# A change to a kernel

A Trainium2 kernel in raw Bass for eight cores. Each change is traced through the code before it is run; then its result is given, and at the end why.

## The inputs

From the reference program:

~~~python
kernel_name = 'mk_xattn_seq_d2_seqx_r8_94ce6d'
~~~

The reference program's inputs, by name, type and shape, before any split over the cores:

~~~text
x: float32 [4, 256, 256]
ctx_2048: float32 [4, 256, 256]
mask_BxS2_bf1: bool [4, 256]
L0_xattn_Wq: float32 [256, 256]
L0_xattn_Wk: float32 [256, 256]
L0_xattn_Wv: float32 [256, 256]
L0_xattn_Wo: float32 [256, 256]
L0_xattn_ln_gamma: float32 [256]
L0_xattn_ln_beta: float32 [256]
L0_xattn_gate: float32 [1]
L1_xattn_ln1_scale: float32 [256]
L1_xattn_ln1_offset: float32 [256]
L1_xattn_wq1: float32 [256, 2048]
L1_xattn_bq1: float32 [2048]
L1_xattn_wk1: float32 [256, 2048]
L1_xattn_bk1: float32 [2048]
L1_xattn_wv1: float32 [256, 2048]
L1_xattn_bv1: float32 [2048]
L1_xattn_wo1: float32 [2048, 256]
L1_xattn_bo1: float32 [256]
L1_xattn_bias_k1: float32 [1, 1, 16, 128]
L1_xattn_bias_v1: float32 [1, 1, 16, 128]
L1_xattn_ln2_scale: float32 [256]
L1_xattn_ln2_offset: float32 [256]
L1_xattn_wq2: float32 [256, 2048]
L1_xattn_bq2: float32 [2048]
L1_xattn_wk2: float32 [256, 2048]
L1_xattn_bk2: float32 [2048]
L1_xattn_wv2: float32 [256, 2048]
L1_xattn_bv2: float32 [2048]
L1_xattn_wo2: float32 [2048, 256]
L1_xattn_bo2: float32 [256]
L1_xattn_bias_k2: float32 [1, 1, 16, 128]
L1_xattn_bias_v2: float32 [1, 1, 16, 128]
L1_xattn_ln_mlp_scale: float32 [256]
L1_xattn_ln_mlp_offset: float32 [256]
L1_xattn_w_fc1: float32 [256, 1024]
L1_xattn_b_fc1: float32 [1024]
L1_xattn_w_fc2: float32 [1024, 256]
L1_xattn_b_fc2: float32 [256]
~~~

## The kernel

This version passes the check below. Parts that the changes do not touch are left out, as marked.

~~~python
from contextlib import ExitStack
import numpy as np
import concourse.bass as bass
from concourse import mybir
from concourse.alu_op_type import AluOpType as ALU
ACT = mybir.ActivationFunctionType
F32 = mybir.dt.float32
F32R = mybir.dt.float32r
U8 = mybir.dt.uint8
AX_X = mybir.AxisListType.X
P = 128
CORES = 8
BATCH, SEQ, HID = 4, 256, 256
QH = BATCH * SEQ // CORES // P
assert QH == 1
KT = HID // P
TT = SEQ // P
HEADS = 16
EPS = 1e-5
HD0 = HID // HEADS
SLOT0 = 32
HT0 = P // HD0
G0_PAIR = SLOT0 // HD0
HG0 = P // SLOT0
NG0 = HEADS // HG0
SCALE0 = float(HD0) ** -0.5
LAYERS = 2
HD = 128
SCALE = float(HD) ** -0.5
QUAD = 4
QW = QUAD * HD
QUADS = LAYERS * HEADS // QUAD
LQ = HEADS // QUAD
PAIRS = LAYERS * HEADS // 2
LP = HEADS // 2
TOK = SEQ + 1
KW = SEQ + 2
FF = 1024
FT = FF // P
WARM_UP = 10
VSLOTS = 4
PT_SLOTS = 4
WSLOTS = 2
COPIES = 8
W2_AT, W2_PARTS = 10, 4
C_LN = 0
NORMS = 4
C_GATE = C_LN + NORMS * 2 * KT
C_B1 = C_GATE + 1
C_OWN = C_B1 + FT
C_FIRST = C_OWN + G0_PAIR
C_BQ = C_FIRST
C_BK = C_BQ + LAYERS * HEADS
C_BIASK = C_BK + LAYERS * HEADS
C_BIASV = C_BIASK + LAYERS * HEADS
C_END = C_BIASV + LAYERS * HEADS
G0 = HEADS // 2
V, K, Q, A = "V", "K", "Q", "A"
GATED_FILL = {1: [(K, 0)], 2: [(K, 1)], 3: [(V, 0, 0)], 4: [(V, 0, 1)], 5: [(V, 1, 0)], 6: [(V, 1, 1)], 7: [(K, 2)],
              8: [(K, 3)], 9: [(V, 2, 0)]}
END_FILL = [
    {"transposes": [], "values": [(V, 2, 1)], "output": [(V, 3, 0), (V, 3, 1)], "norm": [(K, 4)], "queries": [(K, 5)]},
    {"transposes": [(K, 10)], "values": [(V, 5, 1)], "output": [(V, 6, 0), (K, 11)], "norm": [(K, 12)],
     "queries": [(K, 13)]},
]
STEP_FILL = {
    0: [(K, 6)], 1: [(K, 7)], 2: [(K, 8)], 3: [], 4: [(K, 9)], 5: [(V, 4, 0)], 6: [(V, 4, 1)], 7: [(V, 5, 0)],
    8: [(V, 6, 1)], 9: [], 10: [], 11: [], 12: [(K, 14)], 13: [(K, 15)], 14: [(V, 7, 0)], 15: [(V, 7, 1)],
}
BETA_AT = {2: -6, 3: -5, 4: 0, 5: 1, 6: 7, 7: 9}
GATED_AT = -(G0 + 3)
ACT_HI = {-12: [(K, 0, 0), (K, 0, 1)], -10: [(V, 0, 0), (V, 0, 1)], -9: [(V, 1, 0)], -8: [(V, 1, 1)],
          -7: [(K, 1, 0), (K, 1, 1)], -6: [(V, 2, 0), (V, 2, 1)], -5: [(K, 2, 0), (K, 2, 1)],
          -4: [(V, 3, 0)], -3: [(V, 3, 1)], -1: [(K, 3, 0), (K, 3, 1)],
          0: [(K, 4, 0), (K, 4, 1)], 1: [(V, 4, 0)], 2: [(V, 4, 1)], 3: [(V, 5, 0), (V, 5, 1)],
          4: [(K, 5, 0), (K, 5, 1)], 5: [(K, 6, 0), (K, 6, 1)], 6: [(V, 6, 0), (V, 6, 1)],
          8: [(K, 7, 0)], 9: [(K, 7, 1)], 10: [(V, 7, 0)], 11: [(V, 7, 1)]}
POOL_LO = {-12: [(K, 0, 0)], -10: [(V, 0, 0), (V, 0, 1)], -9: [(V, 1, 0)],
           -8: [(V, 1, 1)], -7: [(K, 1, 0), (K, 1, 1)], -6: [(V, 2, 0), (V, 2, 1)],
           -5: [(K, 2, 0), (K, 2, 1)], -4: [(V, 3, 0)], -3: [(V, 3, 1)], -1: [(K, 3, 0), (K, 3, 1)],
           0: [(K, 4, 0), (K, 4, 1)], 1: [(V, 4, 0)], 2: [(V, 4, 1)], 3: [(V, 5, 0), (V, 5, 1)],
           4: [(K, 5, 0), (K, 5, 1)], 5: [(K, 6, 0), (K, 6, 1)], 6: [(V, 6, 0), (V, 6, 1)],
           8: [(K, 7, 0)], 9: [(K, 7, 1)], 10: [(V, 7, 0)], 11: [(V, 7, 1)]}
def projection_order():
    order = ["Q0", "LN0", "K0"]
    for k in range(G0 + 2):
        order += GATED_FILL.get(k, [])
    for l in range(LAYERS):
        first, end = l * LP, END_FILL[l]
        order += end["transposes"] + end["values"] + end["output"] + end["norm"]
        order += [(Q, first)] + end["queries"] + [(Q, first + 1)]
        for p in range(first, first + LP):
            order += STEP_FILL[p]
            if p + 2 < first + LP:
                order.append((Q, p + 2))
    order += [(A, PAIRS - 1)] + [("F", i) for i in range(FT // 2)]
    return order
RING = projection_order()
RING_AT = {item: i for i, item in enumerate(RING)}
RING_BANKS = 3
def build_program(nc, x_rows, x_t, ctx_rows, ctx_t, mask_rows, cols, ident_in, w0q, w0k, w0v, w0o,
                  wv, wk, wq, wo, bv_rows, out_rows, w1, w2, out):
    with ExitStack() as ctx:
        def sb(name, shape, dt=F32, on=ctx):
            return on.enter_context(nc.sbuf_tensor(name, shape, dt))
        def sem(name):
            return ctx.enter_context(nc.semaphore(name))
        sc = ctx.enter_context(nc.psum_tensor("sc", [P, 2, 512], F32))
        pt_ps = ctx.enter_context(nc.psum_tensor("pt_ps", [P, 512], F32))
        a_ps = ctx.enter_context(nc.psum_tensor("a_ps", [P, 512], F32))
        o_ps = ctx.enter_context(nc.psum_tensor("o_ps", [P, 512], F32))
        ring = [ctx.enter_context(nc.psum_tensor(f"ring{i}", [P, 512], F32)) for i in range(RING_BANKS)]
        def ring_bank(item):
            return ring[RING_AT[item] % RING_BANKS]
        prm = sb("prm", [P, C_END])
        ident = sb("ident", [P, P])
        x = sb("x", [P, HID])
        xb = sb("xb", [P, HID])
        xn = sb("xn", [P, HID])
        zero, eps = sb("zero", [P, P]), sb("eps", [P, 1])
        hT = sb("hT", [P, KT, P])
        rows_b = sb("rows_b", [P, LAYERS + 1, HID])
        ln_st, ln_mv = sb("ln_st", [P, TT, 6]), sb("ln_mv", [P, TT, 2])
        ln_sd, ln_rstd = sb("ln_sd", [P, TT]), sb("ln_rstd", [P, TT])
        ctxH, ctxL = sb("ctxH", [P, KT, SEQ], F32R), sb("ctxL", [P, KT, SEQ], F32R)
        unread = sb("unread", [P, 2 * NORMS])
        told = sb("told", [P, 2])
        nb, sm, rs = sb("nb", [P, 2, 2]), sb("sm", [P, 2, 2]), sb("rs", [P, 2, 2])
        pr = sb("pr", [P, 2, 2, KW])
        pt = sb("pt", [P, PT_SLOTS, 512])
        wv_raw, wk_raw, wq_raw = [sb(n, [P, 2, KT * QW]) for n in ("wv_raw", "wk_raw", "wq_raw")]
        wo_raw = sb("wo_raw", [P, 2, QUAD * HID])
        wvH, wvL = sb("wvH", [P, WSLOTS, KT, QW], F32R), sb("wvL", [P, WSLOTS, KT, QW], F32R)
        wkH, wkL = sb("wkH", [P, WSLOTS, KT, QW], F32R), sb("wkL", [P, WSLOTS, KT, QW], F32R)
        woH, woL = sb("woH", [P, 2, QUAD, HID], F32R), sb("woL", [P, 2, QUAD, HID], F32R)
        bv_s, beta_s = sb("bv_s", [QUADS, 2, QW]), sb("beta_s", [QUADS, QW])
        beta = sb("beta", [P, 2, QW])
        beta_rows = nc.dram_tensor("beta_rows", (QUADS, COPIES, QW), F32).ap()
        kb_d = sb("kb_d", [P, LAYERS * HEADS])
        kb_s = sb("kb_s", [P, LAYERS * HEADS])
        kbH, kbL = sb("kbH", [P, LAYERS * HEADS], F32R), sb("kbL", [P, LAYERS * HEADS], F32R)
        qH, qL = sb("qH", [P, 2, 2, P], F32R), sb("qL", [P, 2, 2, P], F32R)
        kH, kL = sb("kH", [P, VSLOTS, QUAD, KW], F32R), sb("kL", [P, VSLOTS, QUAD, KW], F32R)
        v = sb("v", [P, VSLOTS, TT, QW])
        a_last = sb("a_last", [P, 2, P])
        aH, aL = sb("aH", [P, 2, 2, P], F32R), sb("aL", [P, 2, 2, P], F32R)
        gated = ctx.enter_context(ExitStack())
        rows_in = gated.enter_context(ExitStack())
        c_rows, c_n = sb("c_rows", [P, TT, HID], F32, rows_in), sb("c_n", [P, TT, HID], F32, rows_in)
        rows_in.close()
        s0 = sb("s0", [P, 2, 2, SEQ], F32, gated)
        xt = sb("xt", [P, KT, P], F32, gated)
        anT = sb("anT", [P, KT, SEQ], F32, gated)
        w0q_s, w0k_s, w0v_s = [sb(n, [P, KT, HID], F32, gated) for n in ("w0q_s", "w0k_s", "w0v_s")]
        w0o_s = sb("w0o_s", [P, NG0, HID], F32, gated)
        q0mH, q0mL = [sb(n, [P, G0_PAIR, KT * P], F32R, gated) for n in ("q0mH", "q0mL")]
        k0H, k0L = [sb(n, [P, KT, SEQ], F32R, gated) for n in ("k0H", "k0L")]
        v0p = sb("v0p", [P, TT, HEADS, SLOT0], F32, gated)
        mask8, maskb = sb("mask8", [P, SEQ], U8, gated), sb("maskb", [P, SEQ], F32, gated)
        a0 = sb("a0", [P, NG0, P], F32, gated)
        gated.close()
        w1_s = sb("w1_s", [P, KT, FF])
        w2_s, w2H, w2L = sb("w2_s", [P, FT, HID]), sb("w2H", [P, FT, HID], F32R), sb("w2L", [P, FT, HID], F32R)
        gel = wq_raw[:, 0].rearrange("p (f q) -> p f q", q=P)
        gelH, gelL = [t[:, 0].rearrange("p k (f q) -> p (k f) q", q=P) for t in (wvH, wvL)]
        res = sb("res", [P, HID])
        d_w0q, d_first, d_prm, d_w0k, d_w0v, d_w0o = [
            sem("d_" + n) for n in ("w0q", "first", "prm", "w0k", "w0v", "w0o")]
        d_crows = [sem(f"d_crows{t}") for t in range(TT)]
        c_dev, c_rs = sem("c_dev"), sem("c_rs")
        d_mask, d_x, d_rows, d_w1, d_w2, d_out = [
            sem("d_" + n) for n in ("mask", "x", "rows", "w1", "w2", "out")]
        ident_in_place, c_tr, x_tr, x_cp = [sem(n) for n in ("ident_in_place", "c_tr", "x_tr", "x_cp")]
        d_wv, d_wk, d_wq, d_beta = [[sem(f"d_{n}{i}") for i in range(2)] for n in ("wv", "wk", "wq", "beta")]
        d_bv, d_rows_out, d_wk_first = sem("d_bv"), sem("d_rows_out"), sem("d_wk_first")
        d_wo = [[sem(f"d_wo{i}{h}") for h in range(2)] for i in range(2)]
        c_hi, c_lo = sem("c_hi"), sem("c_lo")
        wv_hi, wv_lo, wk_hi, wk_lo = [
            [sem(f"{n}{i}") for i in range(WSLOTS)] for n in ("wv_hi", "wv_lo", "wk_hi", "wk_lo")]
        wo_hi, wo_lo = sem("wo_hi"), sem("wo_lo")
        beta_done, kb_diff, kb_scaled, kb_hi, kb_lo, kb_in = [
            sem(n) for n in ("beta_done", "kb_diff", "kb_scaled", "kb_hi", "kb_lo", "kb_in")]
        ln_stat, ln_agg, ln_dev, ln_rs, ln_xn, ln_tr, ln_aff = [
            sem(n) for n in ("ln_stat", "ln_agg", "ln_dev", "ln_rs", "ln_xn", "ln_tr", "ln_aff")]
        consts, last_aff = sem("consts"), sem("last_aff")
        q0_mm, q0m_hi, q0m_lo, k0_mm, k0_hi, k0_lo, v0_mm, v0_zero, v0_cp = [
            sem(n) for n in ("q0_mm", "q0m_hi", "q0m_lo", "k0_mm", "k0_hi", "k0_lo",
                             "v0_mm", "v0_zero", "v0_cp")]
        mask_s, mask_ready, gate_t, a0_cp, o0_mm = [
            sem(n) for n in ("mask_s", "mask_ready", "gate_t", "a0_cp", "o0_mm")]
        s_mm, s_max, s_exp, s_rs, s_norm, t_mm, pt_cp, pv_mm = [
            sem(n) for n in ("s_mm", "s_max", "s_exp", "s_rs", "s_norm", "t_mm", "pt_cp", "pv_mm")]
        a_hi, a_lo, o_mm, x_add, xb_add = [sem(n) for n in ("a_hi", "a_lo", "o_mm", "x_add", "xb_add")]
        q_mm, q_hi, q_lo, k_mm, k_hi, k_lo, v_mm, v_add = [
            sem(n) for n in ("q_mm", "q_hi", "q_lo", "k_mm", "k_hi", "k_lo", "v_mm", "v_add")]
        f1_mm, f1_gelu, w2_hi, w2_lo, gel_hi, gel_lo, f2_mm, f2_add = [
            sem(n) for n in ("f1_mm", "f1_gelu", "w2_hi", "w2_lo", "gel_hi", "gel_lo", "f2_mm", "f2_add")]
        as_f32 = lambda ap: ap.bitcast(F32)
        def w2_part(tile, i):
            f = FT // W2_PARTS
            return tile[:, i * f:(i + 1) * f, :]
        def context_bank(kt):
            return (ring_bank("LN0"), pt_ps)[kt]
        def gated_head(k, h):
            return k // 2 * HG0 + k % 2 + 2 * h
        def three_passes(pe, dst, lhs, rhs, first, last):
            pe.matmul(dst, lhs[0], rhs[0], start=first, stop=False)
            pe.matmul(dst, lhs[0], rhs[1], start=False, stop=False)
            return pe.matmul(dst, lhs[1], rhs[0], start=False, stop=last)
        def released(item):
            if item == "Q0":
                return q0m_lo, G0_PAIR
            if item == "LN0":
                return ln_aff, KT
            if item == "K0":
                return k0_lo, KT
            if item[0] == A:
                return a_hi, 2 * PAIRS
            if item[0] == "F":
                return f1_gelu, 2 * item[1] + 2
            if item[0] == V:
                return v_add, item[1] * TT + item[2] + 1
            return (k_lo, item[1] + 1) if item[0] == K else (q_lo, 2 * item[1] + 2)
        def split_count(n, halves):
            return n // WSLOTS * 2 + halves
        def heads_bank(p, h):
            hh = h if p == PAIRS - 1 else p % 2 * 2 + h
            return (ring_bank((A, p)) if p == PAIRS - 1 else a_ps)[:, hh * P:(hh + 1) * P]
        def half(ap, h):
            return ap[:, h * 512:(h + 1) * 512]
        def flat(ap):
            return ap.rearrange("p a b -> p (a b)")
        block = ctx.enter_context(nc.Block())
        @block.sync
        def _(sp):
            def load_wv(n):
                if n >= 2:
                    sp.wait_ge(wv_hi[(n - 2) % WSLOTS], split_count(n - 2, 2))
                    sp.wait_ge(wv_lo[(n - 2) % WSLOTS], split_count(n - 2, 2))
                sp.dma_start(wv_raw[:, n % 2, :], wv[n]).then_inc(d_wv[n % 2], 16)
            def load_wk(n):
                if n >= 2:
                    sp.wait_ge(wk_hi[(n - 2) % WSLOTS], split_count(n - 2, 2))
                    sp.wait_ge(wk_lo[(n - 2) % WSLOTS], split_count(n - 2, 2))
                sp.dma_start(wk_raw[:, n % 2, :], wk[n]).then_inc(d_wk[n % 2], 16)
            def load_beta(n):
                if n >= 2:
                    sp.wait_ge(v_add, TT * (n - 2) + TT)
                if n == 0:
                    sp.wait_ge(d_rows_out, 16)
                src = beta_rows[n]
                spread = bass.AP(tensor=src.tensor, offset=src.offset, ap=[[QW, COPIES], [0, P // COPIES], [1, QW]])
                sp.dma_start(beta[:, n % 2, :], spread).then_inc(d_beta[n % 2], 16)
            def load_wq(n):
                if n >= 2:
                    sp.wait_ge(q_mm, 2 * (n - 2) + 2)
                sp.dma_start(wq_raw[:, n % 2, :], wq[n]).then_inc(d_wq[n % 2], 16)
            def load_wo(n, h):
                if n >= 2:
                    sp.wait_ge(wo_hi, 2 * (n - 2) + h + 1)
                    sp.wait_ge(wo_lo, 2 * (n - 2) + h + 1)
                sp.dma_start(half(wo_raw[:, n % 2], h), half(wo[n], h)).then_inc(d_wo[n % 2][h], 16)
            def load_rows():
                sp.dma_start(flat(rows_b[:, :, :]), bass.AP(tensor=out_rows.tensor, offset=out_rows.offset,
                                                            ap=[[0, P], [1, (LAYERS + 1) * HID]])).then_inc(d_rows, 16)
            def load_w1():
                sp.wait_ge(x_add, 1)
                sp.dma_start(flat(w1_s[:, :, :]), w1).then_inc(d_w1, 16)
            def load_w2():
                sp.wait_ge(x_add, 1)
                sp.dma_start(flat(w2_s[:, :, :]), w2).then_inc(d_w2, 16)
            for t in range(TT):
                sp.dma_start(c_rows[:, t, :], ctx_rows[:, t * HID:(t + 1) * HID]).then_inc(d_crows[t], 16)
            sp.dma_start(x[:, :], x_rows).then_inc(d_x, 16)
            sp.dma_start(flat(w0q_s[:, :, :]), w0q).then_inc(d_w0q, 16)
            sp.dma_start(prm[:, 0:C_FIRST], cols[:, 0:C_FIRST]).then_inc(d_first, 16)
            sp.dma_start(flat(w0k_s[:, :, :]), w0k).then_inc(d_w0k, 16)
            sp.dma_start(prm[:, C_FIRST:C_END], cols[:, C_FIRST:C_END]).then_inc(d_prm, 16)
            sp.dma_start(mask8[:, :], mask_rows).then_inc(d_mask, 16)
            sp.dma_start(flat(w0v_s[:, :, :]), w0v).then_inc(d_w0v, 16)
            sp.dma_start(half(wk_raw[:, 0, :], 0), half(wk[0], 0)).then_inc(d_wk_first, 16)
            sp.dma_start(half(wk_raw[:, 0, :], 1), half(wk[0], 1)).then_inc(d_wk[0], 16)
            sp.wait_ge(beta_done, 1)
            sp.dma_start(beta_rows, beta_s[:, :].unsqueeze(1).to_broadcast([QUADS, COPIES, QW])).then_inc(d_rows_out, 16)
            load_wv(0)
            load_wv(1)
            load_beta(0)
            load_wk(1)
            sp.dma_start(flat(w0o_s[:, :, :]), w0o).then_inc(d_w0o, 16)
            load_beta(1)
            done_at = {item[:2]: step for step in sorted(POOL_LO) for item in POOL_LO[step]}
            later = [(max(2 * (n - 2) + h, n + h - 2), load_wo, n, h) for n in range(1, QUADS) for h in range(2)]
            for n in range(2, QUADS):
                later += [(done_at[V, n - 2], load_wv, n), (BETA_AT[n], load_beta, n),
                          (done_at[K, n - 2], load_wk, n), (2 * (n - 2) - 1, load_wq, n)]
            later += [(-8, load_wq, 0), (-6, load_wq, 1), (-5, load_wo, 0, 0), (-5, load_wo, 0, 1)]
            later += [(5, load_w2), (7, load_w1), (-4.5, load_rows)]
            for step, load, *quad in sorted(later, key=lambda entry: entry[0]):
                load(*quad)
            sp.wait_ge(f2_add, 1)
            sp.dma_start(out, res[:, :]).then_inc(d_out, 16)
            sp.wait_ge(d_out, 16)
        @block.tensor
        def _(pe):
            def take_bank(item):
                i = RING_AT[item]
                if i >= RING_BANKS:
                    pe.wait_ge(*released(RING[i - RING_BANKS]))
                return ring_bank(item)
            def norm_transposes(i):
                pe.wait_ge(ln_xn, TT + i)
                for kt in range(KT):
                    mm = pe.transpose(pt_ps[:, kt * P:(kt + 1) * P], xn[:, kt * P:(kt + 1) * P], ident[:, :])
                mm.then_inc(ln_tr, 1)
            def last_transposes():
                for kt in range(KT):
                    pe.wait_ge(ln_xn, TT + NORMS - 1 + kt)
                    pe.transpose((pt_ps, a_ps)[kt][:, 0:P], xn[:, kt * P:(kt + 1) * P], ident[:, :]).then_inc(ln_tr, 1)
            def project_v(n, tt):
                dst = take_bank((V, n, tt))
                pe.wait_ge(wv_lo[n % WSLOTS], split_count(n, 2))
                for kt in range(KT):
                    t = slice(tt * P, (tt + 1) * P)
                    w = n % WSLOTS
                    mm = three_passes(pe, dst[:, :], (ctxH[:, kt, t], ctxL[:, kt, t]),
                                      (wvH[:, w, kt, :], wvL[:, w, kt, :]), kt == 0, kt == KT - 1)
                mm.then_inc(v_mm, 1)
            def project_k(p):
                dst = take_bank((K, p))
                n = p // 2
                pe.wait_ge(wk_lo[n % WSLOTS], split_count(n, 2))
                for h in range(2):
                    for kt in range(KT):
                        c = (p % 2 * 2 + h) * HD
                        mm = three_passes(pe, dst[:, h * SEQ:(h + 1) * SEQ],
                                          (wkH[:, n % WSLOTS, kt, c:c + HD], wkL[:, n % WSLOTS, kt, c:c + HD]),
                                          (ctxH[:, kt, :], ctxL[:, kt, :]), kt == 0, kt == KT - 1)
                mm.then_inc(k_mm, 1)
            def project_q(p):
                dst = take_bank((Q, p))
                n = p // 2
                pe.wait_ge(d_wq[n % 2], 16 * (n // 2 + 1))
                pe.wait_ge(ln_aff, KT * (p // LP + 2))
                for h in range(2):
                    for kt in range(KT):
                        c = kt * QW + (p % 2 * 2 + h) * HD
                        mm = pe.matmul(dst[:, h * P:(h + 1) * P], wq_raw[:, n % 2, c:c + HD], hT[:, kt, :],
                                       start=kt == 0, stop=kt == KT - 1)
                mm.then_inc(q_mm, 1)
            def fill(items):
                for item in items:
                    if item[0] == V:
                        project_v(*item[1:])
                    else:
                        project_k(*item[1:])
            def keep_warm(products):
                for _ in range(products):
                    pe.matmul(sc[:, 0, 0:P], zero[:, :], zero[:, :], start=True, stop=True)
            pe.wait_ge(consts, 1)
            keep_warm(WARM_UP - 3)
            pe.wait_ge(ident_in_place, 1)
            for tt in range(TT):
                pe.wait_ge(d_crows[tt], 16)
                for kt in range(KT):
                    c = kt * SEQ + tt * P
                    mm = pe.transpose(o_ps[:, c:c + P], c_rows[:, tt, kt * P:(kt + 1) * P], ident[:, :])
            mm.then_inc(c_tr, 1)
            keep_warm(3)
            pe.wait_ge(d_x, 16)
            for kt in range(KT):
                mm = pe.transpose(sc[:, 1, kt * P:(kt + 1) * P], x[:, kt * P:(kt + 1) * P], ident[:, :])
            mm.then_inc(x_tr, 1)
            keep_warm(2)
            for tt in range(TT):
                pe.wait_ge(ln_xn, tt + 1)
                for kt in range(KT):
                    mm = pe.transpose(context_bank(kt)[:, tt * P:(tt + 1) * P], c_n[:, tt, kt * P:(kt + 1) * P],
                                      ident[:, :])
            mm.then_inc(ln_tr, 1)
            keep_warm(1)
            pe.wait_ge(x_cp, 1)
            pe.wait_ge(d_w0q, 16)
            for t in range(KT):
                for kt in range(KT):
                    mm = pe.matmul(ring_bank("Q0")[:, t * P:(t + 1) * P], w0q_s[:, kt, t * P:(t + 1) * P],
                                   xt[:, kt, :], start=kt == 0, stop=kt == KT - 1)
            mm.then_inc(q0_mm, 1)
            def gated_keys(t):
                if t == 0:
                    keep_warm(1)
                    pe.wait_ge(d_w0k, 16)
                    pe.wait_ge(ln_aff, KT)
                else:
                    pe.wait_ge(k0_lo, t)
                for kt in range(KT):
                    mm = pe.matmul(ring_bank("K0")[:, t * SEQ:(t + 1) * SEQ], w0k_s[:, kt, t * P:(t + 1) * P],
                                   anT[:, kt, :], start=kt == 0, stop=kt == KT - 1)
                mm.then_inc(k0_mm, 1)
            def gated_rows(tt):
                pe.wait_ge(d_w0v, 16)
                for kt in range(KT):
                    mm = pe.matmul(a_ps[:, tt * HID:(tt + 1) * HID], anT[:, kt, tt * P:(tt + 1) * P],
                                   w0v_s[:, kt, :], start=kt == 0, stop=kt == KT - 1)
                if tt == TT - 1:
                    mm.then_inc(v0_mm, 1)
            def transposes(s):
                pe.wait_ge(s_norm, s + 1)
                if s >= 1:
                    pe.wait_ge(pt_cp, s)
                for h in range(2):
                    for tt in range(TT):
                        c = (h * TT + tt) * P
                        mm = pe.transpose(pt_ps[:, c:c + P], pr[:, s % 2, h, tt * P:(tt + 1) * P], ident[:, :])
                mm.then_inc(t_mm, 1)
            def gated_scores(k):
# ... lines 416 to 421 left out
                passes = (q0mH, k0H), (q0mH, k0L), (q0mL, k0H)
                for i, (q0, k0) in enumerate(passes):
                    for h in range(2):
                        r = gated_head(k, h) % HT0 // G0_PAIR * SLOT0
# ... lines 426 to 442 left out
            def gated_output(g):
                if g == 0:
                    pe.wait_ge(d_w0o, 16)
                    pe.wait_ge(c_lo, 1)
                pe.wait_ge(a0_cp, g + 1)
                mm = pe.matmul(o_ps[:, 0:HID], a0[:, g, :], w0o_s[:, g, :], start=g == 0, stop=g == NG0 - 1)
                if g == NG0 - 1:
                    mm.then_inc(o0_mm, 1)
# ... lines 451 to 554 left out
            output(p - 3)
            pe.wait_ge(xb_add, LAYERS)
            pe.matmul(o_ps[:, 0:HID], ident[:, :], xb[:, :], start=False, stop=False)
            transposes(G0 + p)
            values(p - 1)
            output(p - 2)
            values(p)
            output(p - 1)
            output(p)
            keep_warm(9)
            last_transposes()
            keep_warm(1)
            pe.wait_ge(d_w1, 16)
            first_two = [(0, 0), (2, 0), (0, 1), (2, 1)]
            for f, kt in first_two + [(f, kt) for f in (1, 3, 4, 5, 6, 7) for kt in range(KT)]:
                i, j = f // 2, f % 2
                if j == 0 and kt == 0:
                    take_bank(("F", i))
                if f == 0:
                    if kt == 0:
                        pe.wait_ge(ln_aff, KT * (NORMS - 1) + 1)
                    else:
                        pe.wait_ge(last_aff, 1)
                mm = pe.matmul(ring_bank(("F", i))[:, j * P:(j + 1) * P], w1_s[:, kt, f * P:(f + 1) * P], hT[:, kt, :],
                               start=kt == 0, stop=kt == KT - 1)
                if j == 1 and kt == KT - 1:
                    mm.then_inc(f1_mm, 1)
            pe.wait_ge(w2_lo, W2_PARTS)
            pe.wait_ge(xb_add, LAYERS + 1)
            for f in range(FT):
                pe.wait_ge(gel_lo, f // 2 + 1)
                mm = three_passes(pe, o_ps[:, 0:HID], (gelH[:, f, :], gelL[:, f, :]), (w2H[:, f, :], w2L[:, f, :]),
                                  f == 0, f == FT - 1)
            mm.then_inc(f2_mm, 1)
        @block.scalar
        def _(act):
            def norm_affine(i, kt, dst, src):
                act.wait_ge(ln_tr, i + 1)
                c = C_LN + i * 2 * KT + kt
                act.activation(dst, src, ACT.Identity, bias=prm[:, c + KT:c + KT + 1],
                               scale=prm[:, c:c + 1]).then_inc(ln_aff, 1)
            def gated_keys_hi(t):
                act.wait_ge(k0_mm, t + 1)
                act.activation(k0H[:, t, :], ring_bank("K0")[:, t * SEQ:(t + 1) * SEQ], ACT.Copy).then_inc(k0_hi, 1)
            def load_table(func, i):
                act.activation(unread[:, i:i + 1], eps[:, :], func)
            def norm_deviation(i):
                act.wait_ge(ln_agg, TT + i)
                act.activation(ln_sd[:, 0:1], ln_mv[:, 0:1, 1], ACT.Sqrt,
                               bias=eps[:, :]).then_inc(ln_dev, 1)
            def splits_hi(step):
                for kind, n, h in ACT_HI.get(step, []):
                    raw, hi, loaded, done, used = {
                        V: (wv_raw, wvH, d_wv, wv_hi, v_mm), K: (wk_raw, wkH, d_wk, wk_hi, k_mm)}[kind]
                    if (kind, n, h) == (K, 0, 0):
                        act.wait_ge(d_wk_first, 16)
                    else:
                        act.wait_ge(loaded[n % 2], 16 * (n // 2 + 1))
                    if n >= WSLOTS:
                        act.wait_ge(used, 2 * (n - WSLOTS) + 2)
                    act.activation(half(flat(hi[:, n % WSLOTS]), h), half(raw[:, n % 2, :], h),
                                   ACT.Copy).then_inc(done[n % WSLOTS], 1)
            def exponentials(s, src, scale, width):
                act.wait_ge(s_max, s + 1)
                if s >= 2:
                    act.wait_ge(t_mm, s - 1)
                    act.wait_ge(s_rs, s - 1)
                for h in range(2):
                    e = act.activation(pr[:, s % 2, h, 0:width], src[:, h, 0:width], ACT.Exp,
                                       bias=nb[:, s % 2, h:h + 1], scale=scale, accum_out=sm[:, s % 2, h:h + 1])
                e.then_inc(s_exp, 1)
            def copy_transposed(s):
                act.wait_ge(t_mm, s + 1)
                if s >= PT_SLOTS:
                    act.wait_ge(pv_mm, s - PT_SLOTS + 1)
                act.activation(pt[:, s % PT_SLOTS, :], pt_ps[:, :], ACT.Copy).then_inc(pt_cp, 1)
            def key_hi(p):
                act.wait_ge(k_mm, p + 1)
                n = p // 2
                if n >= VSLOTS:
                    act.wait_ge(s_mm, G0 + 2 * (n - VSLOTS) + 2)
                act.activation(kH[:, n % VSLOTS, p % 2 * 2:p % 2 * 2 + 2, 0:SEQ],
                               ring_bank((K, p))[:, :].rearrange("p (h t) -> p h t", h=2),
                               ACT.Copy, scale=SCALE).then_inc(k_hi, 1)
            def query_hi(p):
                act.wait_ge(q_mm, p + 1)
                if p >= 2:
                    act.wait_ge(s_mm, G0 + p - 1)
                for h in range(2):
                    c = C_BQ + 2 * p + h
                    act.activation(qH[:, p % 2, h, :], ring_bank((Q, p))[:, h * P:(h + 1) * P], ACT.Identity,
                                   bias=prm[:, c:c + 1]).then_inc(q_hi, 1)
            def values_hi(p):
                act.wait_ge(pv_mm, G0 + p + 1)
                if p >= 2:
                    act.wait_ge(o_mm, p - 1)
                for h in range(2):
                    c = C_BIASV + 2 * p + h
                    dst = aH[:, p % 2, h, :] if p < PAIRS - 1 else a_last[:, h, :]
                    act.activation(dst, heads_bank(p, h), ACT.Identity, bias=prm[:, c:c + 1]).then_inc(a_hi, 1)
            def fill_hi(items):
                for item in items:
                    if item[0] == K:
                        key_hi(item[1])
            act.dma_start(flat(bv_s[:, :, :]), bv_rows).then_inc(d_bv, 16)
            act.wait_ge(consts, 2)
            load_table(ACT.Sqrt, 0)
            for t in range(TT):
                act.wait_ge(ln_agg, t + 1)
                act.activation(ln_sd[:, t:t + 1], ln_mv[:, t, 1:2], ACT.Sqrt,
                               bias=eps[:, :]).then_inc(ln_dev if t == TT - 1 else c_dev, 1)
            load_table(ACT.Exp, 1)
            act.wait_ge(d_first, 16)
            norm_affine(0, 0, anT[:, 0, :], context_bank(0)[:, 0:SEQ])
            act.wait_ge(c_tr, 1)
            act.activation(flat(ctxH[:, :, :]), o_ps[:, :], ACT.Copy).then_inc(c_hi, 1)
            act.activation(prm[:, C_GATE:C_GATE + 1], prm[:, C_GATE:C_GATE + 1], ACT.Tanh).then_inc(gate_t, 1)
            act.wait_ge(q0_mm, 1)
            for i in range(G0_PAIR):
                act.activation(q0mH[:, i, :], ring_bank("Q0")[:, 0:KT * P], ACT.Copy,
                               scale=prm[:, C_OWN + i:C_OWN + i + 1]).then_inc(q0m_hi, 1)
            gated_keys_hi(0)
            act.wait_ge(kb_scaled, 1)
            act.activation(kbH[:, :], kb_s[:, :], ACT.Copy).then_inc(kb_hi, 1)
            splits_hi(GATED_AT - 1)
            for k in range(G0 + 3):
                if k >= 4 and k % 2 == 0:
                    g = (k - 4) // 2
                    act.wait_ge(pv_mm, k - 2)
                    act.activation(a0[:, g, :], a_ps[:, g * P:(g + 1) * P], ACT.Copy).then_inc(a0_cp, 1)
                if 2 <= k < G0 + 2:
                    copy_transposed(k - 2)
                if k == 1:
                    gated_keys_hi(1)
                fill_hi(GATED_FILL.get(k - 1, []))
                splits_hi(GATED_AT + k)
                if k < G0:
                    exponentials(k, s0[:, k % 2], -1.0, SEQ)
            for l in range(LAYERS):
                first, last = l * LP, (l + 1) * LP - 1
                load_table(ACT.Sqrt, 2 * l + 2)
                norm_deviation(l + 1)
                load_table(ACT.Exp, 2 * l + 3)
                fill_hi(END_FILL[l]["output"])
                for kt in range(KT):
                    norm_affine(l + 1, kt, hT[:, kt, :], pt_ps[:, kt * P:(kt + 1) * P])
                fill_hi(END_FILL[l]["norm"])
                query_hi(first)
                fill_hi(END_FILL[l]["queries"])
                query_hi(first + 1)
                for p in range(first, min(last + 2, PAIRS - 2)):
                    if p > first:
                        copy_transposed(G0 + p - 1)
                    if p <= last:
                        exponentials(G0 + p, sc, 1.0, TOK)
                    fill_hi(STEP_FILL[p] if p <= last else END_FILL[l + 1]["transposes"])
                    if p + 2 <= last:
                        query_hi(p + 2)
                    if first < p:
                        values_hi(p - 1)
                    if p <= last:
                        splits_hi(p)
                    if p == last + 1:
                        fill_hi(END_FILL[l + 1]["values"])
            p = PAIRS - 1
            copy_transposed(G0 + p - 2)
            exponentials(G0 + p - 1, sc, 1.0, TOK)
            values_hi(p - 2)
            copy_transposed(G0 + p - 1)
            exponentials(G0 + p, sc, 1.0, TOK)
            copy_transposed(G0 + p)
            values_hi(p - 1)
            values_hi(p)
            load_table(ACT.Sqrt, 2 * NORMS - 2)
            norm_deviation(NORMS - 1)
            norm_affine(NORMS - 1, 0, hT[:, 0, :], pt_ps[:, 0:P])
            load_table(ACT.Gelu, 2 * NORMS - 1)
            for f in range(FT):
                act.wait_ge(f1_mm, f // 2 + 1)
                act.activation(gel[:, f, :], ring_bank(("F", f // 2))[:, f % 2 * P:(f % 2 + 1) * P], ACT.Gelu,
                               bias=prm[:, C_B1 + f:C_B1 + f + 1]).then_inc(f1_gelu, 1)
        @block.vector
        def _(dve):
            def norm(i, srcs, dsts, done, parts=1):
                for t, src in enumerate(srcs):
                    dve.bn_stats(ln_st[:, t, :], src).then_inc(ln_stat, 1)
                dve.wait_ge(ln_stat, done + len(srcs))
                for t in range(len(srcs)):
                    dve.bn_aggr(ln_mv[:, t, :], ln_st[:, t, :]).then_inc(ln_agg, 1)
                t = len(srcs)
                dve.wait_ge(ln_dev, i + 1)
                dve.reciprocal(ln_rstd[:, 0:t], ln_sd[:, 0:t]).then_inc(ln_rs, 1)
                dve.wait_ge(ln_rs, i + 1)
                w = HID // parts
                for t, (src, dst) in enumerate(zip(srcs, dsts)):
                    for c in range(parts):
                        dve.tensor_scalar(dst[:, c * w:(c + 1) * w], src[:, c * w:(c + 1) * w], ln_mv[:, t, 0:1],
                                          ln_rstd[:, t:t + 1], ALU.subtract, ALU.mult).then_inc(ln_xn, 1)
            def maxima(p):
                s = G0 + p
                dve.wait_ge(s_mm, s + 1)
                dve.wait_ge(s_exp, s - 1)
                dve.tensor_reduce(nb[:, s % 2, :], sc[:, :, 0:TOK], AX_X, ALU.max, negate=True).then_inc(s_max, 1)
            def normalise(s):
                dve.wait_ge(s_exp, s + 1)
                dve.reciprocal(rs[:, s % 2, :], sm[:, s % 2, :]).then_inc(s_rs, 1)
                dve.wait_ge(s_rs, s + 1)
                for h in range(2):
                    t = dve.tensor_scalar(pr[:, s % 2, h, 0:SEQ], pr[:, s % 2, h, 0:SEQ],
                                          rs[:, s % 2, h:h + 1], None, ALU.mult, ALU.add, accum_out=told[:, h:h + 1])
                t.then_inc(s_norm, 1)
            def value_add(n, tt):
                dve.wait_ge(v_mm, TT * n + tt + 1)
                dve.wait_ge(d_beta[n % 2], 16 * (n // 2 + 1))
                if n >= VSLOTS:
                    dve.wait_ge(pv_mm, G0 + 2 * (n - VSLOTS) + 2)
                dve.tensor_tensor(v[:, n % VSLOTS, tt, :], ring_bank((V, n, tt))[:, :], beta[:, n % 2, :],
                                  ALU.add).then_inc(v_add, 1)
            def key_lo(p):
                n = p // 2
                dve.wait_ge(k_hi, p + 1)
                hh = p % 2 * 2
                dve.scalar_tensor_tensor(kL[:, n % VSLOTS, hh:hh + 2, 0:SEQ],
                                         ring_bank((K, p))[:, :].rearrange("p (h t) -> p h t", h=2), SCALE,
                                         as_f32(kH[:, n % VSLOTS, hh:hh + 2, 0:SEQ]),
                                         ALU.mult, ALU.subtract).then_inc(k_lo, 1)
            def query_lo(p):
                dve.wait_ge(q_hi, 2 * p + 2)
                for h in range(2):
                    c = C_BQ + 2 * p + h
                    dve.scalar_tensor_tensor(qL[:, p % 2, h, :], ring_bank((Q, p))[:, h * P:(h + 1) * P],
                                             prm[:, c:c + 1], as_f32(qH[:, p % 2, h, :]),
                                             ALU.add, ALU.subtract).then_inc(q_lo, 1)
            def values_lo(p):
                dve.wait_ge(a_hi, 2 * p + 2)
                for h in range(2):
                    c, hh = C_BIASV + 2 * p + h, p % 2 * 2 + h
                    dve.scalar_tensor_tensor(aL[:, p % 2, h, :], a_ps[:, hh * P:(hh + 1) * P], prm[:, c:c + 1],
                                             as_f32(aH[:, p % 2, h, :]), ALU.add, ALU.subtract).then_inc(a_lo, 1)
            def split_wo_hi(n, h):
                dve.wait_ge(d_wo[n % 2][h], 16 * (n // 2 + 1))
                if n >= 2:
                    dve.wait_ge(o_mm, 2 * (n - 2) + 2)
                dve.tensor_copy(half(flat(woH[:, n % 2]), h), half(wo_raw[:, n % 2], h)).then_inc(wo_hi, 1)
            def fill_lo(items):
                for item in items:
                    if item[0] == V:
                        value_add(*item[1:])
                    else:
                        key_lo(item[1])
            def mask_queries():
                src = ring_bank("Q0")[:, 0:KT * P]
                dve.wait_ge(q0m_hi, G0_PAIR)
                for i in range(G0_PAIR):
                    dve.scalar_tensor_tensor(q0mL[:, i, :], src, prm[:, C_OWN + i:C_OWN + i + 1],
                                             as_f32(q0mH[:, i, :]), ALU.mult, ALU.subtract).then_inc(q0m_lo, 1)
            def gated_keys_lo(t):
                dve.wait_ge(k0_hi, t + 1)
                dve.tensor_tensor(k0L[:, t, :], ring_bank("K0")[:, t * SEQ:(t + 1) * SEQ], as_f32(k0H[:, t, :]),
                                  ALU.subtract).then_inc(k0_lo, 1)
            def gated_values_copy():
                dve.wait_ge(v0_zero, 1)
                dve.wait_ge(v0_mm, 1)
                dve.tensor_copy(v0p[:, :, :, 0:HD0].rearrange("p t h d -> p (t h) d"),
                                a_ps[:, :].rearrange("p (n d) -> p n d", d=HD0)).then_inc(v0_cp, 1)
            def gated_maxima(k):
                dve.wait_ge(s_mm, k + 1)
                if k >= 2:
                    dve.wait_ge(s_exp, k - 1)
                for h in range(2):
                    t = dve.tensor_tensor_reduce(
                        out=s0[:, k % 2, h, :], in0=sc[:, h, 0:SEQ], in1=maskb[:, :],
                        scale=-1.0, scalar=3.0e38, op0=ALU.add, op1=ALU.min, accum_out=nb[:, k % 2, h:h + 1])
                t.then_inc(s_max, 1)
# ... lines 829 to 842 left out
            dve.wait_ge(x_tr, 1)
            dve.tensor_copy(flat(xt[:, :, :]), sc[:, 1, 0:KT * P]).then_inc(x_cp, 1)
            dve.wait_ge(d_first, 16)
            dve.wait_ge(ln_tr, 1)
            dve.tensor_scalar(anT[:, 1, :], context_bank(1)[:, 0:SEQ], prm[:, C_LN + 1:C_LN + 2],
                              prm[:, C_LN + KT + 1:C_LN + KT + 2], ALU.mult, ALU.add).then_inc(ln_aff, 1)
            dve.wait_ge(c_hi, 1)
            dve.tensor_tensor(flat(ctxL[:, :, :]), o_ps[:, :], as_f32(flat(ctxH[:, :, :])),
                              ALU.subtract).then_inc(c_lo, 1)
            dve.wait_ge(d_mask, 16)
# ... lines 853 to 861 left out
            dve.wait_ge(wk_hi[0], 2)
            dve.tensor_tensor(half(flat(wkL[:, 0]), 1), half(wk_raw[:, 0, :], 1), as_f32(half(flat(wkH[:, 0]), 1)),
                              ALU.subtract).then_inc(wk_lo[0], 1)
            gated_maxima(1)
# ... lines 866 to 941 left out
        def _(pool):
            def key_bias(n):
                if n >= VSLOTS:
                    pool.wait_ge(s_mm, G0 + 2 * (n - VSLOTS) + 2)
                for dst, src in ((kH, kbH), (kL, kbL)):
                    t = pool.tensor_scalar(dst[:, n % VSLOTS, :, SEQ:KW],
                                           as_f32(src[:, n * QUAD:(n + 1) * QUAD]).unsqueeze(2).to_broadcast(
                                               [P, QUAD, KW - SEQ]), 1.0, 1.0, ALU.mult, ALU.mult)
                t.then_inc(kb_in, 1)
            def splits_lo(step):
                for kind, n, h in POOL_LO.get(step, []):
                    raw, hi, lo, ready, done = {
                        V: (wv_raw, wvH, wvL, wv_hi, wv_lo), K: (wk_raw, wkH, wkL, wk_hi, wk_lo)}[kind]
                    pool.wait_ge(ready[n % WSLOTS], split_count(n, h + 1))
                    pool.tensor_tensor(half(flat(lo[:, n % WSLOTS]), h), half(raw[:, n % 2, :], h),
                                       as_f32(half(flat(hi[:, n % WSLOTS]), h)),
                                       ALU.subtract).then_inc(done[n % WSLOTS], 1)
            def split_wo_lo(n, h):
                pool.wait_ge(wo_hi, 2 * n + h + 1)
                if n >= 2:
                    pool.wait_ge(o_mm, 2 * (n - 2) + 2)
                pool.tensor_tensor(half(flat(woL[:, n % 2]), h), half(wo_raw[:, n % 2], h),
                                   as_f32(half(flat(woH[:, n % 2]), h)), ALU.subtract).then_inc(wo_lo, 1)
            pool.wait_ge(consts, 1)
            pool.affine_select(ident[:, :], zero[:, :], [[-1, P]], ALU.not_equal, 1.0, base=0,
                               channel_multiplier=1).then_inc(ident_in_place, 1)
            pool.memset(v0p[:, :, :, :], 0.0).then_inc(v0_zero, 1)
            pool.wait_ge(d_bv, 16)
            pool.tensor_tensor(beta_s[:, :], bv_s[:, 0, :], bv_s[:, 1, :], ALU.subtract).then_inc(beta_done, 1)
            pool.wait_ge(d_prm, 16)
            pool.tensor_tensor(kb_d[:, :], prm[:, C_BIASK:C_BIASK + LAYERS * HEADS],
# ... lines 973 to 1000 left out
def _by_partition(a):
    n = a.shape[0] // P
    return a.reshape(n, P, a.shape[1]).transpose(1, 0, 2).reshape(P, -1)
def _layout(i):
# ... lines 1005 to 1013 left out
    own = np.arange(P)[:, None] // HD0 % G0_PAIR == np.arange(G0_PAIR)[None, :]
# ... lines 1015 to 1021 left out
    def quads(name):
        w = np.stack(layer(name)).reshape(LAYERS, KT, P, LQ, QW)
        return w.transpose(0, 3, 2, 1, 4).reshape(QUADS, P, KT * QW)
    wo = np.stack(layer("wo")).reshape(LAYERS, LQ, QUAD, HD, HID).transpose(0, 1, 3, 2, 4).reshape(QUADS, P, -1)
    bv_rows = np.stack([np.stack(layer("bv")).reshape(QUADS, QW), np.stack(layer("bias_v")).reshape(QUADS, QW)], 1)
    shared = {
        "cols": cols, "ident_in": np.eye(P, dtype=np.float32),
        "w0q": _by_partition(f["L0_xattn_Wq"].T), "w0k": _by_partition(f["L0_xattn_Wk"].T),
        "w0v": _by_partition(f["L0_xattn_Wv"].T), "w0o": w0o.reshape(P, -1),
        "wv": quads("wv"), "wk": quads("wk"), "wq": quads("wq"), "wo": wo,
        "bv_rows": bv_rows.reshape(QUADS, 2 * QW),
        "out_rows": np.concatenate(layer("bo") + [f[pre + "b_fc2"]]).reshape(1, -1),
        "w1": _by_partition(f[pre + "w_fc1"]), "w2": _by_partition(f[pre + "w_fc2"]),
    }
    maps = []
    for c in range(CORES):
        b, q = c // (CORES // BATCH), c % (CORES // BATCH)
        rows = f["x"][b, q * P:(q + 1) * P]
        mask = f["mask_BxS2_bf1"][b:b + 1].view(np.uint8)
        maps.append({"x_rows": rows, "x_t": _by_partition(rows.T), "ctx_rows": _by_partition(f["ctx_2048"][b]),
                     "ctx_t": _by_partition(f["ctx_2048"][b].T), "mask_rows": np.broadcast_to(mask, (P, SEQ)),
                     **shared})
    return [{k: np.ascontiguousarray(v) for k, v in m.items()} for m in maps]
def kernel(**inputs):
    import concourse.bacc as bacc
    from concourse.bass_utils import run_bass_kernel_spmd
    nc = bacc.Bacc("TRN2", target_bir_lowering=False, num_devices=CORES)
    maps = _layout(inputs)
    args = {name: nc.dram_tensor(name, a.shape, mybir.dt.from_np(a.dtype), kind="ExternalInput").ap()
            for name, a in maps[0].items()}
    out = nc.dram_tensor("out", (P, HID), F32, kind="ExternalOutput").ap()
    build_program(nc, **args, out=out)
    r = run_bass_kernel_spmd(nc, maps, core_ids=list(range(CORES)))
    return np.stack([r.results[c]["out"] for c in range(CORES)]).reshape(BATCH, SEQ, HID)
~~~

## The check

Each version is built for the chip and then run in the instruction-level simulator with its race detector on. The run must end, and the outputs must be finite and agree with the reference within bounds. A version can fail by a data race, a semaphore race, a deadlock, NaN or inf, wrong values, a read of memory that it has not written, or a refusal by the build. The simulator fills memory that was never written with NaN and refuses most reads of bytes that still belong to an earlier tile.

## Change 1, to the kernel above

~~~diff
--- before.py
+++ after.py
@@ -43,6 +43,7 @@
 WSLOTS = 2
 COPIES = 8
 W2_AT, W2_PARTS = 10, 4
+TOUCHED = 16
 C_LN = 0
 NORMS = 4
 C_GATE = C_LN + NORMS * 2 * KT
@@ -125,6 +126,7 @@
         ctxH, ctxL = sb("ctxH", [P, KT, SEQ], F32R), sb("ctxL", [P, KT, SEQ], F32R)
         unread = sb("unread", [P, 2 * NORMS])
         told = sb("told", [P, 2])
+        touch = sb("touch", [TOUCHED, 3, 8])
         nb, sm, rs = sb("nb", [P, 2, 2]), sb("sm", [P, 2, 2]), sb("rs", [P, 2, 2])
         pr = sb("pr", [P, 2, 2, KW])
         pt = sb("pt", [P, PT_SLOTS, 512])
@@ -172,7 +174,7 @@
             sem("d_" + n) for n in ("mask", "x", "rows", "w1", "w2", "out")]
         ident_in_place, c_tr, x_tr, x_cp = [sem(n) for n in ("ident_in_place", "c_tr", "x_tr", "x_cp")]
         d_wv, d_wk, d_wq, d_beta = [[sem(f"d_{n}{i}") for i in range(2)] for n in ("wv", "wk", "wq", "beta")]
-        d_bv, d_rows_out, d_wk_first = sem("d_bv"), sem("d_rows_out"), sem("d_wk_first")
+        d_bv, d_rows_out, d_wk_first, d_touch = sem("d_bv"), sem("d_rows_out"), sem("d_wk_first"), sem("d_touch")
         d_wo = [[sem(f"d_wo{i}{h}") for h in range(2)] for i in range(2)]
         c_hi, c_lo = sem("c_hi"), sem("c_lo")
         wv_hi, wv_lo, wk_hi, wk_lo = [
@@ -298,6 +300,7 @@
             for step, load, *quad in sorted(later, key=lambda entry: entry[0]):
                 load(*quad)
             sp.wait_ge(f2_add, 1)
+            sp.wait_ge(d_touch, 3 * 16)
             sp.dma_start(out, res[:, :]).then_inc(d_out, 16)
             sp.wait_ge(d_out, 16)
         @block.tensor
@@ -656,9 +659,11 @@
                 for item in items:
                     if item[0] == K:
                         key_hi(item[1])
-            act.dma_start(flat(bv_s[:, :, :]), bv_rows).then_inc(d_bv, 16)
+            for i, src in enumerate((x_rows, w0q, w0k)):
+                act.dma_start(touch[:, i, :], src[0:P:P // TOUCHED, 0:8]).then_inc(d_touch, 16)
             act.wait_ge(consts, 2)
             load_table(ACT.Sqrt, 0)
+            act.dma_start(flat(bv_s[:, :, :]), bv_rows).then_inc(d_bv, 16)
             for t in range(TT):
                 act.wait_ge(ln_agg, t + 1)
                 act.activation(ln_sd[:, t:t + 1], ln_mv[:, t, 1:2], ACT.Sqrt,
~~~

### Trace

1. The diff, hunk by hunk.
 - `TOUCHED = 16`: a new constant.
 - `touch = sb("touch", [TOUCHED, 3, 8])`: a new SBUF tensor, 16 partitions, 24 fp32, 96 bytes per partition, allocated between `told` and `nb`.
 - `d_touch`: one new semaphore.
 - Sync queue: `sp.wait_ge(d_touch, 3 * 16)` before the store of `out`.
 - Scalar queue: three small DMAs from `x_rows`, `w0q`, `w0k` into `touch`; the load of `bv_s` moves from the head of the queue to after `load_table(ACT.Sqrt, 0)`.

2. Shapes of the new DMAs. `src[0:P:P // TOUCHED, 0:8]` is `0:128:8, 0:8`, so rows 0, 8, ..., 120 and 8 columns: [16, 8]. `x_rows` is [128, 256]; `w0q` and `w0k` come from `_by_partition` of a [256, 256] matrix, so [128, 512]. The last row is 120 and the last column 7, both inside. The destination `touch[:, i, :]` is [16, 8] with i = 0, 1, 2. Dtypes are fp32 on both sides, assuming the inputs are fp32 as `F32` tiles elsewhere load them, so no cast is asked of an ACT-queue DMA. The last dimension is contiguous, 32 bytes a run. The step of 8 rows is on the DRAM side, and the SBUF side steps one partition in dim 0.

3. Do the three DMAs overlap each other? Destinations are columns 0-7, 8-15 and 16-23 of each row: disjoint. Sources are inputs that nobody writes. `touch` has no reader and no other writer. Its address is its own, since it is allocated on the outer stack before `gated` opens. The reads beside SP's reads of the same DRAM are read against read.

4. Semaphore `d_touch`. Increments are 3 × 16 = 48 and the only wait is for 48. Can different increments meet it? Three DMAs in flight share one semaphore, and the Trainium skill's page on DMA warns that a partial threshold may be filled by a later DMA's engines. Here the threshold is the full total, so every increment is needed. No intermediate value is waited on. That hazard is absent.

5. Can the new wait hang? The DMAs stand at the head of the scalar queue with no wait before them, so they issue at once; SP reaches the wait after `f2_add`. No cycle: the three depend on nothing.

6. The moved load. `d_bv` gets 16 after `act.wait_ge(consts, 2)` and the table load. Who waits? Pool: `pool.wait_ge(d_bv, 16)` before `beta_s`, after ident and the memset of `v0p`. SP then waits `beta_done, 1`. Might `consts` depend on Pool after that wait, or on SP after `beta_done`? Pool's own `pool.wait_ge(consts, 1)` precedes `ident_in_place`, so the first increment comes from elsewhere. The lines that raise `consts` are left out (829 to 842 would hold the head of the vector stream). The old code waited for `consts` 2 at the same point of ACT, before the first `Sqrt`.
 A cycle would need the second `consts` increment to sit behind something that `bv_s` feeds. `eps` is a constant needed by `load_table` reading `eps[:, :]`. Pool's visible stream from `pool.wait_ge(consts, 1)` through the wait on `d_bv` shows no `consts` increment. If the vector queue raises it, the head of its stream would need something fed by `beta_done`; the printed consumers of that are SP's `beta_rows` store and later loads. The c_rows, x and weight loads are issued before SP's wait.

7. Is `load_table(ACT.Sqrt, 0)` slowed by the load, or does it touch `bv_s`? It writes `unread[:, 0:1]` and reads `eps`. The DMA reads `bv_rows` and writes `bv_s`, which nothing else writes. The neighbour after it waits on `ln_agg`, which comes from vector and depends on `d_crows`. SP issued those unconditionally, so the queue moves on.

8. Does a read of `bv_s` elsewhere rely on its early arrival? `beta_s` is the printed reader, guarded by `d_bv`. The shape `[QUADS, 2, QW]` = [8, 2, 512] is filled whole by `bv_rows` [8, 1024]. Unchanged.

9. Space: growth is 96 bytes per partition, perhaps 128 with padding. The total depends on how `gated` space is reused beside later tensors. Summing the outer stack:
 - prm 154×4 = 616, ident 512, x, xb, xn 3072, zero 512, hT 1024, rows_b 3072, ctx 4096, pr 4128, pt 8192: about 25 KiB.
 - raw wv, wk, wq 24576, wo_raw 8192; wvH to wkL 32768; woH, woL 16384: 80 KiB.
 - beta, bv_s, beta_s 10240; q 4096; kH, kL 33024; v 16384; a 5120: about 67 KiB.
 - w1_s 8192, the w2 three 24576, res 1024: 33 KiB.
 About 206 KiB against 208 is close, so bytes are needed.10. In bytes, correcting the rough sum:
 - Through `pt`: 25400. With raw tiles 58168, high/low weights 107320, bias rows 117560, kb 118072, q 122168, kH/kL 155192, v 171576, a tiles 176696.
 - `gated` adds 33024, giving 209720; the later overlay adds 33792, giving 210488.
 Against about 212,800 (224 KiB less the 16 KiB scratch), about 2,300 bytes remain, enough for 96 plus rounding. Do overlay neighbours shift dangerously? Both stacks start at the same shifted base, so the relative overlap of `w1_s` and `w2_s` with `gated` tiles is kept, short of rounding; 96 is a multiple of 32.

11. Semaphore count: one more. The printed names, with lists expanded, come to roughly 120, under the 256 on the core, of which some are reserved. At exit, SP waits for `d_touch` 48, so no touch DMA is left in flight.

12. Weighing. No value path changes; the extra loads are unread prefetches. The riskiest new access is the shared-semaphore triple into `touch`, closed by `sp.wait_ge(d_touch, 3 * 16)` at the exact total. The remaining risk is the unseen raiser of `consts`. The forecast is a pass.

Verdict before the run: it passes the check (chance of passing: 93 in 100).

### Result

The version passed the check. It also gave the right result on a Trainium2 chip.

## Why change 1 passed

A near version failed with a semaphore race:

~~~text
SemaphoreRace: The program ends on core 0 but no engine of the core is ordered after these semaphore increments. Wait for each on core 0 before the program ends (a plain Pool drain also waits for Pool's own DMAs):
  semaphore $131 d_touch: Activation (I-1435) (incremented it to 16), Activation (I-1436) (incremented it to 32), Activation (I-1437) (incremented it to 48)
~~~

From that version to this one:

~~~diff
--- before.py
+++ after.py
@@ -301,4 +301,5 @@
                 load(*quad)
             sp.wait_ge(f2_add, 1)
+            sp.wait_ge(d_touch, 3 * 16)
             sp.dma_start(out, res[:, :]).then_inc(d_out, 16)
             sp.wait_ge(d_out, 16)
~~~

The change could most easily have broken at the end of the program. The scalar queue issues three DMAs into `touch`, each with `.then_inc(d_touch, 16)`, and nothing reads `touch`, so no consumer would wait for them. The line that orders them is `sp.wait_ge(d_touch, 3 * 16)`, which stands before the store of `out`.

The near version lacks exactly that line. Its message says that the program ends with no engine ordered after the increments to 16, 32 and 48. The rule that decides the case comes from the message: each such increment must be waited for before the program ends.

48 is the full sum of the three increments, so the wait needs every DMA to land. The DMA page of the Trainium skill warns that a partial threshold on a shared semaphore can be met early; no partial threshold is used here.

The moved `bv_rows` load keeps its own semaphore and Pool's `pool.wait_ge(d_bv, 16)`. Pool's printed wait on `consts` stands ahead of that wait. The three destinations are disjoint columns and the sources are inputs. What a chip would do with the near version is not run.

The trace in hindsight. Step 11 decided it, with step 4's total of 48: "SP waits for `d_touch` 48, so no touch DMA is left in flight".

Step 9 is false in "prm 154×4 = 616": `C_END` is 27 + 128 = 155, so 620 bytes. Step 10's 25400 already holds the 620, and its 210488 recounts correctly.

Step 11 is false in "roughly 120": the printed names expand to 106, still under 256.

Step 6 is too broad in "The c_rows, x and weight loads are issued before SP's wait": the loads of `w0q`, `w0k`, `w0v` and `wk[0]` are, but `load_wv(0)`, `load_wv(1)`, `load_wk(1)` and the load of `w0o_s` stand after `sp.wait_ge(beta_done, 1)`, as do the `wq` and `wo` loads.

Step 6 rested on left-out lines for who raises `consts`. The pass settles that the moved load closes no cycle, and that the tensors fit.

To carry over. When a change adds DMAs whose destination nobody reads, check that some engine waits for the full sum of their increments before the program ends. When it also moves a load behind a wait, check that the wait's producer does not depend on that load.
